# A change to a kernel

A Trainium2 kernel in raw Bass. Each change is traced through the code before it is run; then its result is given, and at the end why.

## The inputs

From the reference program:

~~~python
kernel_name = 'mk_decoder_preln_d1_seqx_r4_6c532a'
~~~

The reference program's inputs, by name, type and shape:

~~~text
x: float32 [16, 128, 512]
ctx_2048: float32 [16, 128, 512]
L0_attn_w_qkv: float32 [512, 1536]
L0_attn_w_proj: float32 [512, 512]
L0_xattn_w: float32 [512]
L0_xattn_u: float32 [512]
L0_ffn_Wg: float32 [8, 512]
L0_ffn_W1: float32 [8, 352, 512]
L0_ffn_W2: float32 [8, 352, 512]
L0_ffn_W3: float32 [8, 512, 352]
~~~

## The kernel

This version passes the check below. Parts that the changes do not touch are left out, as marked.

~~~python
from contextlib import ExitStack
import concourse.bass as bass
from concourse import mybir
F32 = mybir.dt.float32
F32R = mybir.dt.float32r
U32 = mybir.dt.uint32
I32 = mybir.dt.int32
ALU = mybir.AluOpType
ACT = mybir.ActivationFunctionType
AX_X = mybir.AxisListType.X
P = 128
D = 512
KD = D // P
H = 16
HD = D // H
HB = P // HD
NEG = -1e38
EPS = 1e-5
E = 8
FH = 352
KF = 3
W12 = KD * 2 * FH
WE = W12 + KF * D
NS = 40
WQ = WE // 4
SCALE = float(HD) ** -0.5
CONSTS = [("ident", P), ("cos", HD), ("sin", HD), ("iota", P), ("tri", P), ("ones", P), ("mask", P),
          ("thr", 15), ("tok", 32), ("spare", 1)]
def wait_prev(eng, sem, n):
    if isinstance(n, int) and n <= 0:
        return
    eng.wait_ge(sem, n)
def decoder(nc, x, ctxT, w_qkv, w_proj, wkv_wu, wgT, w_moe, consts, x3_dram, out):
    B = x.shape[0] // P
    with ExitStack() as ctx:
        def sb(name, shape, dt=F32):
            return ctx.enter_context(nc.sbuf_tensor(name, shape, dt))
        def ps(name, shape):
            return ctx.enter_context(nc.psum_tensor(name, shape, F32))
        def sem(name):
            return ctx.enter_context(nc.semaphore(name))
        t0 = ps("t0", [P, D])
        vp = ps("vp", [P, D])
        qk_ps = ps("qk_ps", [P, 2, D])
        tp = ps("tp", [P, 2, D])
# ... lines 46 to 53 left out
        wexp = wbig[:].rearrange("p (b s n) -> p b s n", b=2, s=2)
        wraw = sb("wraw", [P, WE])
# ... lines 56 to 88 left out
        o_sb = sb("o_sb", [P, D])
# ... lines 90 to 94 left out
        kn = sb("kn", [P, D])
        kT = sb("kT", [P, D])
# ... lines 97 to 121 left out
        names = """const_in w_tab_in wg_in stats1 mean1 lnv1 rstd1_ok xn_ok xnT_ps xhi xlo q_ps k_ps v_ps
        rope_a rope_b rope_c qk_ok ropeq_read ropek_read v_ok qT_ps kT_ps qT_ok kb_ok zero_ok s_ps
        mx_ok nb_ok exp_ok pt_ps pt_ok pv_ps rinv_ok o_ok oT_ps ohi olo proj_ps x1_ok st2 mv2_ok
        ln2 rs2 kn_ok knT_ps kT_ok vT_in ev_ok tab_ok om_ok kk_ok dm_ok rla rlb ea_ok ez_ok p_ok q_ok ap_ok
        nd_ok lnd rd_ok y_ok yT_ps x2_ok st3 mv3_ok ln3 rs3 x3_ok x3_out ones_ok wsplit_act wsplit_dve
        out_done wlo_ok whi_ok x2_out spare_out x3T_ps x3T_ok sc_ps sc_ok top_ok oh_ok
        ds_ok e12_ok rk_ps sl_ok sel_ok inv_ps tab_set step m_idg m_xg m_xT m_xhi m_xlo m_gu m_silu m_h m_hT
        m_hhi m_hlo m_y m_yok m_sc held held_x held_y""".split()
# ... lines 130 to 136 left out
        def schedule(eng, body):
            for i in range(5):
                body(i, True, i >= 1, i >= 2, i >= 3, i >= 4)
            with eng.Fori(5, B) as i:
                body(i, True, True, True, True, True)
            for i in range(B, B + 4):
                body(i, False, i < B + 1, i < B + 2, i < B + 3, True)
        def slots(eng, body):
            n = eng.value_load(nslot[0:1, 0:1], min_val=E - 3, max_val=NS - 4) + 3
            for k in range(3):
                body(k, True, k >= 1, k >= 2)
            with eng.Fori(3, n) as k:
                body(k, True, True, True)
            body(n, False, True, True)
            body(n + 1, False, False, True)
        def split_next(eng, k, rest):
            code = eng.value_load(tab[0:1, 1, bass.ds(k - 2, 1)], min_val=8, max_val=8 * E + 7)
            for half in range(2):
                with eng.If((code >> half) & 1 == 1):
                    other = (code >> 2) & 1
                    nxt = code >> 3
                    if not rest and half == 0:
                        wait_prev(eng, s["m_y"], k - 2)
                    if not rest:
                        eng.wait_ge(wraw_in[half], 16 * nxt + 16)
                    for q in (2 * half, 2 * half + 1):
                        a = q * WQ
                        hi = wexp[:, bass.ds(other, 1), 0, a:a + WQ].rearrange("p o n -> p (o n)")
                        lo = wexp[:, bass.ds(other, 1), 1, a:a + WQ].rearrange("p o n -> p (o n)")
                        if rest:
                            eng.wait_ge(s["whi_ok"], 4 * nxt + q + 1)
                            nc.vector.tensor_tensor(lo, wraw[:, a:a + WQ], hi.bitcast(F32), ALU.subtract).then_inc(s["wlo_ok"], 1)
                        else:
                            nc.scalar.activation(hi, wraw[:, a:a + WQ], ACT.Copy).then_inc(s["whi_ok"], 1)
        sel_p = wexp[:, 1].rearrange("p s n -> p (s n)")[:, 0:2 * B * P].rearrange("p (a n) -> p a n", n=P)
        sel_v = wexp[:, 1].rearrange("p s n -> p (s n)")[:, 2 * B * P:2 * B * (P + 3 * NS)].rearrange(
            "p (a v n) -> p a v n", v=3, n=NS)
        pos = [0]
        def tmp(*shape):
            n = 1
            for d in shape:
                n *= d
            a = scratch[:, pos[0]:pos[0] + n]
            pos[0] += n
            if len(shape) == 1:
                return a
            names = "abcd"[:len(shape)]
            return a.rearrange(f"p ({' '.join(names)}) -> p {' '.join(names)}", **dict(zip(names, shape)))
# ... lines 185 to 191 left out
        def _(pool):
            def rotate(i, A, Bs, U, C, Ds):
                e = i - 4
                if Ds:
                    pool.wait_ge(s["rd_ok"], e + 1)
                    wait_prev(pool, s["yT_ps"], e)
                    nc.gpsimd.tensor_tensor(yT[:], apq[:, 0, :], rden[:], ALU.mult).then_inc(s["y_ok"], 1)
                if A:
                    for w, read in enumerate(("ropeq_read", "ropek_read")):
                        pool.wait_ge(s["rope_a"], 2 * i + w + 1)
                        pool.wait_ge(s[read], 2 * i + 2)
                        nc.gpsimd.tensor_tensor(qk[:, w, :], qk[:, w, :], rot[:, w, :], ALU.add).then_inc(s["qk_ok"], 1)
# ... lines 204 to 210 left out
            def gather():
                nc.gpsimd.indirect_dma_start(xn[:], None, x3_dram, bass.IndirectOffsetOnAxis(ap=idg[:], axis=0)).then_inc(s["m_xg"], 16)
            pool.wait_ge(s["m_idg"], 1)
            gather()
            def carry(c, sem):
                nc.gpsimd.tensor_tensor(holdp[:, c:c + 1], holdp[:, 2:3], holdp[:, 2:3], ALU.add).then_inc(sem, 1)
            def scatter(j):
                wait_prev(pool, s["held_y"], j)
                pool.wait_ge(s["m_yok"], j + 1)
                carry(1, s["held_y"])
                nc.gpsimd.indirect_dma_start(out, bass.IndirectOffsetOnAxis(ap=ids_out[:], axis=0), o_sb[:], None,
                                             compute_op=ALU.add).then_inc(s["m_sc"], 16)
            def moe(k, X, M1, M2):
                if X:
                    wait_prev(pool, s["held_x"], k)
                    pool.wait_ge(s["m_idg"], k + 2)
                    pool.wait_ge(s["m_xT"], k + 1)
                    carry(0, s["held_x"])
                    gather()
                if M2 and not (isinstance(k, int) and k < 3):
                    scatter(k - 3)
            slots(pool, moe)
# ... lines 233 to 237 left out
        def _(sp):
            sp.dma_start(cst[:], consts).then_inc(s["const_in"], 16)
            xv = x.rearrange("(b t) d -> t b d", t=P)
            sp.dma_start(xres[:, 0:1, :], xv[:, 0:1, :]).then_inc(x_in[0], 16)
            for k in range(KD):
                sp.dma_start(wqkv_raw[:, k, :], w_qkv[k * P:(k + 1) * P, :]).then_inc(wq_in[k], 16)
            sp.dma_start(wproj_raw, w_proj.rearrange("(k p) n -> p k n", p=P)).then_inc(wp_in, 16)
            sp.dma_start(wg_sb[:], wgT).then_inc(s["wg_in"], 16)
            sp.dma_start(wu_in[:], wkv_wu).then_inc(s["w_tab_in"], 16)
            for g, (a, b) in enumerate(groups[1:]):
                sp.dma_start(xres[:, a:b, :], xv[:, a:b, :]).then_inc(x_in[g + 1], 16)
            sp.wait_ge(s["zero_ok"], 1)
            sp.dma_start(x3_dram[B * P:B * P + P, :], o_sb[:]).then_inc(s["spare_out"], 16)
            sp.dma_start(out[B * P:B * P + P, :], o_sb[:]).then_inc(s["spare_out"], 16)
            def load_expert(e):
                for half in range(2):
                    if e > 0:
                        sp.wait_ge(s["wlo_ok"], 4 * (e - 1) + 2 * half + 2)
                    a = 2 * half * WQ
                    sp.dma_start(wraw[:, a:a + 2 * WQ], w_moe[e][:, a:a + 2 * WQ]).then_inc(wraw_in[half], 16)
            def body(i, A, Bs, U, C, Ds):
                if isinstance(i, int) and i == B + 2:
                    load_expert(1)
                if C:
                    c = i - 3
                    wait_prev(sp, s["ev_ok"], c)
                    sp.dma_start(vT[:].rearrange("p (k t) -> p k t", k=KD), ctxT[bass.ds(c, 1)].rearrange("o p k t -> p (o k) t")).then_inc(s["vT_in"], 16)
                if isinstance(i, int) and i == B:
                    sp.wait_ge(s["kT_ps"], B)
                    load_expert(0)
                if Ds:
                    e = i - 4
                    sp.wait_ge(s["x2_ok"], e + 1)
                    sp.dma_start(out[bass.ds(e * P, P), :], xres[:, bass.ds(e, 1), :].rearrange("p o n -> p (o n)")).then_inc(s["x2_out"], 16)
                    sp.wait_ge(s["x3_ok"], e + 1)
                    sp.dma_start(x3_dram[bass.ds(e * P, P), :], x3n[:]).then_inc(s["x3_out"], 16)
            schedule(sp, body)
            for e in range(2, E):
                load_expert(e)
            sp.wait_ge(s["x2_out"], 16 * B)
            sp.wait_ge(s["x3_out"], 16 * B)
        @block.tensor
        def _(pe):
            def three(dst, k, hi, lo, w_hi, w_lo, first, last):
                pe.matmul(dst, hi[:, k, :], w_hi, start=first, stop=False)
                pe.matmul(dst, hi[:, k, :], w_lo, start=False, stop=False)
                return pe.matmul(dst, lo[:, k, :], w_hi, start=False, stop=last)
            def turn(dst, src):
                for k in range(KD):
                    mm = pe.transpose(dst[:, k * P:(k + 1) * P], src[:, k * P:(k + 1) * P], idm)
                return mm
            def project(dst, hi, lo, w_hi, w_lo, a):
                for k in range(KD):
                    mm = three(dst, k, hi, lo, w_hi[:, k, a:a + D], w_lo[:, k, a:a + D], k == 0, k == KD - 1)
                return mm
            pe.wait_ge(s["const_in"], 16)
            def body(i, A, Bs, U, C, Ds):
                t, u, c, e = i - 1, i - 2, i - 3, i - 4
                def score(j):
                    pe.matmul(so[:, j % 2, :], qT[:, j, :], kblk[:, j].rearrange("p r n -> p (r n)"),
                              start=True, stop=True).then_inc(s["s_ps"], 1)
                def turn_prob(j):
                    pe.wait_ge(s["exp_ok"], 4 * t + j + 1)
                    for r in range(HB):
                        mm = pe.transpose(tp[:, j % 2, r * P:(r + 1) * P], prob[:, HB * j + r, :], idm)
                    mm.then_inc(s["pt_ps"], 1)
                def pv(j):
                    for r in range(HB):
                        h = HB * j + r
                        a = (h % 8) * (HD + 1)
                        mm = pe.matmul(so[:, h // 8, a:a + HD + 1], probT[:, h, :], vext[:, h, :], start=True, stop=True)
                    mm.then_inc(s["pv_ps"], 1)
                if C:
                    pe.wait_ge(s["kn_ok"], c + 1)
                    if isinstance(i, int) and i <= 4:
                        pe.wait_ge(s["xlo"], i)
                    else:
                        pe.wait_ge(s["sc_ok"], e)
                    turn(t0[:], kn).then_inc(s["knT_ps"], 1)
                if Bs:
                    pe.wait_ge(s["qk_ok"], 2 * t + 2)
                    wait_prev(pe, s["pt_ok"], 4 * t)
                    turn(tp[:, 0, :], qk[:, 0, :]).then_inc(s["qT_ps"], 1)
                    turn(tp[:, 1, :], qk[:, 1, :]).then_inc(s["kT_ps"], 1)
                if Bs:
                    if isinstance(i, int) and i <= 2:
                        wait_prev(pe, s["v_ok"], t)
                    else:
                        pe.wait_ge(s["x1_ok"], i - 2)
                    project(vp[:], xnT_hi, xnT_lo, wqkv_hi, wqkv_lo, 2 * D).then_inc(s["v_ps"], 1)
                if A:
                    pe.wait_ge(s["xn_ok"], i + 1)
                    if C:
                        pe.wait_ge(s["kT_ok"], c + 1)
                    else:
                        wait_prev(pe, s["xlo"], i)
                    turn(t0[:], xn).then_inc(s["xnT_ps"], 1)
                if Bs:
                    pe.wait_ge(s["qT_ok"], t + 1)
                    pe.wait_ge(s["kb_ok"], 4 * t + 4)
                    wait_prev(pe, s["o_ok"], 2 * t)
                    score(0)
                    score(1)
                if U:
                    pe.wait_ge(s["o_ok"], 2 * u + 2)
                    if Bs:
                        pe.wait_ge(s["v_ok"], t + 1)
                    else:
                        pe.wait_ge(s["x1_ok"], u)
                    turn(vp[:], o_sb).then_inc(s["oT_ps"], 1)
                if A:
                    if isinstance(i, int) and i == 0:
                        pe.wait_ge(s["wsplit_dve"], KD)
                        pe.wait_ge(s["wsplit_act"], KD)
                    pe.wait_ge(s["xhi"], i + 1)
                    pe.wait_ge(s["xlo"], i + 1)
                    wait_prev(pe, s["ropeq_read"], 2 * i)
                    project(qk_ps[:, 0, :], xnT_hi, xnT_lo, wqkv_hi, wqkv_lo, 0).then_inc(s["q_ps"], 1)
                if Bs:
                    pe.wait_ge(s["exp_ok"], 4 * t + 1)
                    score(2)
                    turn_prob(0)
                    pe.wait_ge(s["exp_ok"], 4 * t + 2)
                    score(3)
                    turn_prob(1)
                if Ds:
                    pe.wait_ge(s["y_ok"], e + 1)
                    if A:
                        pe.wait_ge(s["xlo"], i + 1)
                    elif C:
                        pe.wait_ge(s["kT_ok"], c + 1)
                    else:
                        pe.wait_ge(s["sc_ok"], e)
                    turn(t0[:], yT).then_inc(s["yT_ps"], 1)
                if U:
                    if isinstance(i, int) and i == 2:
                        pe.wait_ge(s["wsplit_dve"], KD + 1)
                        pe.wait_ge(s["wsplit_act"], KD + 1)
                    pe.wait_ge(s["ohi"], u + 1)
                    pe.wait_ge(s["olo"], u + 1)
                    project(vp[:], oT_hi, oT_lo, wproj_hi, wproj_lo, 0).then_inc(s["proj_ps"], 1)
                if A:
                    wait_prev(pe, s["ropek_read"], 2 * i)
                for k in range(KD):
                    if A:
                        mm = three(qk_ps[:, 1, :], k, xnT_hi, xnT_lo, wqkv_hi[:, k, D:2 * D], wqkv_lo[:, k, D:2 * D],
                                   k == 0, k == KD - 1)
                        if k == KD - 1:
                            mm.then_inc(s["k_ps"], 1)
                    if Bs and k < 2:
                        if k == 0:
                            pe.wait_ge(s["exp_ok"], 4 * t + 3)
                        pe.wait_ge(s["pt_ok"], 4 * t + k + 1)
                        pv(k)
                if Bs:
                    pe.wait_ge(s["pt_ok"], 4 * t + 1)
                    turn_prob(2)
                    pe.wait_ge(s["pt_ok"], 4 * t + 2)
                    turn_prob(3)
                if Ds:
                    pe.wait_ge(s["x3_ok"], e + 1)
                    turn(t0[:], x3n).then_inc(s["x3T_ps"], 1)
                if Bs:
                    pe.wait_ge(s["pt_ok"], 4 * t + 3)
                    pv(2)
                if Ds:
                    if isinstance(i, int) and i == 4:
                        pe.wait_ge(s["wg_in"], 16)
                    pe.wait_ge(s["x3T_ok"], e + 1)
                    for k in range(KD):
                        mm = pe.matmul(t0[:, 0:E], x3T[:, k * P:(k + 1) * P], wg_sb[:, k, :], start=k == 0, stop=k == KD - 1)
                    mm.then_inc(s["sc_ps"], 1)
                if Bs:
                    pe.wait_ge(s["pt_ok"], 4 * t + 4)
                    pv(3)
            schedule(pe, body)
            pe.wait_ge(s["oh_ok"], 3)
            pe.matmul(t0[:, 0:P], at["tri"], picked, start=True, stop=True)
            pe.matmul(t0[:, P:2 * P], at["ones"], picked, start=True, stop=True).then_inc(s["rk_ps"], 1)
            pe.wait_ge(s["sel_ok"], 2)
            for a in range(2 * B):
                mm = pe.matmul(vp[:, 0:3 * NS], sel_p[:, a, :], sel_v[:, a].rearrange("p v n -> p (v n)"),
                               start=a == 0, stop=a == 2 * B - 1)
            mm.then_inc(s["inv_ps"], 1)
            pe.wait_ge(s["tab_set"], 1)
            def moe(k, X, M1, M2):
# ... lines 424 to 428 left out
                if M2:
                    pe.wait_ge(s["m_h"], k - 1)
                    wait_prev(pe, s["m_hlo"], k - 2)
                    for f in range(KF):
                        n = min(P, FH - f * P)
                        mm = pe.transpose(vp[0:n, f * P:(f + 1) * P], hsb[:, f * P:f * P + n], idm)
                    mm.then_inc(s["m_hT"], 1)
                if X:
                    pe.wait_ge(s["m_xg"], 16 * (k + 1))
                    wait_prev(pe, s["m_xlo"], k)
                    turn(t0[:], xn).then_inc(s["m_xT"], 1)
                if M1:
                    pe.wait_ge(s["wlo_ok"], 4 * need)
                    pe.wait_ge(s["m_xlo"], k)
                    wait_prev(pe, s["m_h"], k - 1)
                    for g in range(2):
                        for f in range(KD):
                            a = f * 2 * FH + g * FH
                            w_hi = wexp[:, bass.ds(par1, 1), 0, a:a + FH].rearrange("p o n -> p (o n)")
                            w_lo = wexp[:, bass.ds(par1, 1), 1, a:a + FH].rearrange("p o n -> p (o n)")
                            mm = three(qk_ps[:, g, 0:FH], f, xnT_hi, xnT_lo, w_hi, w_lo, f == 0, f == KD - 1)
                    mm.then_inc(s["m_gu"], 1)
                if M2:
                    pe.wait_ge(s["m_hlo"], k - 1)
                    wait_prev(pe, s["m_yok"], k - 2)
                    for f in range(KF):
                        n = min(P, FH - f * P)
                        a = W12 + f * D
                        w_hi = wexp[0:n, bass.ds(par2, 1), 0, a:a + D].rearrange("p o n -> p (o n)")
                        w_lo = wexp[0:n, bass.ds(par2, 1), 1, a:a + D].rearrange("p o n -> p (o n)")
                        mm = three(tp[:, 0, :], f, oT_hi[0:n], oT_lo[0:n], w_hi, w_lo, f == 0, f == KF - 1)
                    mm.then_inc(s["m_y"], 1)
            slots(pe, moe)
        @block.scalar
        def _(act):
            nc.scalar.preload_act_table_set("natural_log_exp_and_others")
            for k in range(KD):
                act.wait_ge(wq_in[k], 16)
                nc.scalar.activation(wqkv_hi[:, k, :], wqkv_raw[:, k, :], ACT.Copy).then_inc(s["wsplit_act"], 1)
            act.wait_ge(wp_in, 16)
            nc.scalar.activation(wproj_hi, wproj_raw, ACT.Copy).then_inc(s["wsplit_act"], 1)
            for g, (a, b) in enumerate(groups):
                act.wait_ge(s["mean1"], b)
                nc.scalar.activation(ln1[:, a:b], mv1[:, a:b, 1], ACT.Ln, bias=eps_c[:, 0:1]).then_inc(s["lnv1"], 1)
                act.wait_ge(s["lnv1"], g + 1)
                nc.scalar.activation(rstd1[:, a:b], ln1[:, a:b], ACT.Exp, scale=-0.5).then_inc(s["rstd1_ok"], 1)
            def body(i, A, Bs, U, C, Ds):
                t, u, c, e = i - 1, i - 2, i - 3, i - 4
                def exps(j):
                    act.wait_ge(s["nb_ok"], 4 * t + j + 1)
                    wait_prev(act, s["pt_ps"], 4 * t + j - 3 if not isinstance(t, int) or t > 0 else 0)
                    for r in range(HB):
                        h = HB * j + r
                        a = nc.scalar.activation(prob[:, h, :], so[:, j % 2, r * P:(r + 1) * P], ACT.Exp,
                                                 bias=nb[:, h:h + 1], scale=SCALE)
                    a.then_inc(s["exp_ok"], 1)
                def take_prob(j):
                    act.wait_ge(s["pt_ps"], 4 * t + j + 1)
                    wait_prev(act, s["pv_ps"], 4 * t if not isinstance(t, int) or t > 0 else 0)
                    nc.scalar.activation(probT[:, HB * j:HB * j + HB, :].rearrange("p h n -> p (h n)"),
                                         tp[:, j % 2, :], ACT.Copy).then_inc(s["pt_ok"], 1)
                def take_o():
                    act.wait_ge(s["oT_ps"], u + 1)
                    wait_prev(act, s["proj_ps"], u)
                    nc.scalar.activation(oT_hi[:].rearrange("p k n -> p (k n)"), vp[:], ACT.Copy).then_inc(s["ohi"], 1)
                if C:
                    act.wait_ge(s["knT_ps"], c + 1)
                    wait_prev(act, s["kk_ok"], c)
                    nc.scalar.activation(kT[:], t0[:], ACT.Copy).then_inc(s["kT_ok"], 1)
                if U and not Bs:
                    take_o()
                    for q in range(4):
                        if q % 2 == 0:
                            act.wait_ge(wraw_in[q // 2], 16)
                        nc.scalar.activation(wexp[:, 0, 0, q * WQ:(q + 1) * WQ], wraw[:, q * WQ:(q + 1) * WQ],
                                             ACT.Copy).then_inc(s["whi_ok"], 1)
                if Bs:
                    act.wait_ge(s["kT_ps"], t + 1)
                    if isinstance(i, int) and i == 1:
                        act.wait_ge(s["zero_ok"], 1)
                    for r in range(HB):
                        nc.scalar.activation(kblk[HD * r:HD * r + HD, :, r, :],
                                             tp[HD * r:HD * r + HD, 1, :].rearrange("p (k n) -> p k n", k=KD),
                                             ACT.Copy).then_inc(s["kb_ok"], 1)
                if Bs:
                    act.wait_ge(s["v_ps"], t + 1)
                    wait_prev(act, s["pv_ps"], 4 * t)
                    nc.scalar.activation(vext[:, :, 0:HD], vp[:].rearrange("p (h d) -> p h d", h=H),
                                         ACT.Copy).then_inc(s["v_ok"], 1)
                if A:
                    act.wait_ge(s["xnT_ps"], i + 1)
                    wait_prev(act, s["v_ps"], i)
                    nc.scalar.activation(xnT_hi[:].rearrange("p k n -> p (k n)"), t0[:], ACT.Copy).then_inc(s["xhi"], 1)
                if C:
                    act.wait_ge(s["dm_ok"], c + 1)
# ... lines 524 to 527 left out
                if Bs:
                    exps(1)
                if U and Bs:
                    take_o()
                if Bs:
# ... lines 533 to 546 left out
                    act.wait_ge(s["rla"], c + 1)
                    nc.scalar.activation(ea[:], relu[:, 0:2, :], ACT.Exp, scale=-1.0).then_inc(s["ea_ok"], 1)
                if Bs:
                    exps(3)
                if Ds:
                    act.wait_ge(s["mv3_ok"], e + 1)
                    nc.scalar.activation(rstd3[:, 0:1], mv3[:, 1:2], ACT.Ln, bias=eps_c[:, 0:1]).then_inc(s["ln3"], 1)
                    act.wait_ge(s["ln3"], e + 1)
                    nc.scalar.activation(rstd3[:, 1:2], rstd3[:, 0:1], ACT.Exp, scale=-0.5).then_inc(s["rs3"], 1)
                if U:
                    act.wait_ge(s["mv2_ok"], u + 1)
                    nc.scalar.activation(rstd2[:, 0:1], mv2[:, 1:2], ACT.Ln, bias=eps_c[:, 0:1]).then_inc(s["ln2"], 1)
                    act.wait_ge(s["ln2"], u + 1)
                    nc.scalar.activation(rstd2[:, 1:2], rstd2[:, 0:1], ACT.Exp, scale=-0.5).then_inc(s["rs2"], 1)
                if Bs:
                    take_prob(2)
                if Bs:
                    take_prob(3)
                if Ds:
                    act.wait_ge(s["x3T_ps"], e + 1)
                    wait_prev(act, s["sc_ps"], e)
                    if C:
                        act.wait_ge(s["ez_ok"], c + 1)
                    nc.scalar.activation(x3T, t0[:], ACT.Copy).then_inc(s["x3T_ok"], 1)
                if C:
                    act.wait_ge(s["nd_ok"], c + 1)
                    wait_prev(act, s["y_ok"], c)
                    nc.scalar.activation(rden[:], apq[:, 1, :], ACT.Ln).then_inc(s["lnd"], 1)
                    act.wait_ge(s["lnd"], c + 1)
                    nc.scalar.activation(rden[:], rden[:], ACT.Exp, scale=-1.0).then_inc(s["rd_ok"], 1)
            schedule(act, body)
            act.wait_ge(s["ds_ok"], 1)
            nc.scalar.activation(e12, ds12, ACT.Exp).then_inc(s["e12_ok"], 1)
            act.wait_ge(s["tab_set"], 1)
            def moe(k, X, M1, M2):
                if M2:
                    act.wait_ge(s["m_hT"], k - 1)
                    wait_prev(act, s["m_y"], k - 2)
                    nc.scalar.activation(oT_hi[:, 0:KF, :].rearrange("p k n -> p (k n)"), vp[:, 0:KF * P],
                                         ACT.Copy).then_inc(s["m_hhi"], 1)
                    split_next(act, k, False)
                if M1:
# ... lines 589 to 591 left out
                if X:
                    act.wait_ge(s["m_xT"], k + 1)
                    wait_prev(act, s["m_gu"], k)
                    nc.scalar.activation(xnT_hi[:].rearrange("p k n -> p (k n)"), t0[:], ACT.Copy).then_inc(s["m_xhi"], 1)
            slots(act, moe)
        @block.vector
        def _(dve):
            v = nc.vector
            v.memset(eps_c[:], EPS)
            for tile in (kblk, omax, pq, o_sb):
                v.memset(tile[:], 0.0)
            v.memset(vext[:, :, HD:HD + 1], 1.0).then_inc(s["zero_ok"], 1)
            dve.wait_ge(s["zero_ok"], 1)
            for g, (lo, hi) in enumerate(groups):
# ... lines 606 to 610 left out
                if g == 0:
                    for k in range(KD):
                        dve.wait_ge(s["wsplit_act"], k + 1)
                        v.tensor_tensor(wqkv_lo[:, k, :], wqkv_raw[:, k, :], wqkv_hi[:, k, :].bitcast(F32),
                                        ALU.subtract).then_inc(s["wsplit_dve"], 1)
                    dve.wait_ge(s["wsplit_act"], KD + 1)
                    v.tensor_tensor(wproj_lo, wproj_raw, wproj_hi.bitcast(F32),
                                    ALU.subtract).then_inc(s["wsplit_dve"], 1)
            dve.wait_ge(s["w_tab_in"], 16)
            v.tensor_copy(wtab[:, 0], wu_in[:, 0, :].rearrange("p (k o) -> p k o", o=1).broadcast_to([P, KD, P])).then_inc(s["tab_ok"], 1)
# ... lines 621 to 626 left out
            def normalise(dst, src, mean, rstd):
                return v.tensor_scalar(dst, src, mean, rstd, ALU.subtract, ALU.mult)
            def top(a, b):
                dve.wait_ge(s["sc_ok"], b)
                for tile in range(a, b):
                    v.max(top8[:, tile, :], sc_all[:, tile, :]).then_inc(s["top_ok"], 1)
                for tile in range(a, b):
                    dve.wait_ge(s["top_ok"], tile + 1)
                    v.max_index(idx8[:, tile, :], top8[:, tile, :], sc_all[:, tile, :]).then_inc(s["step"], 1)
            def body(i, A, Bs, U, C, Ds):
                t, u, c, e = i - 1, i - 2, i - 3, i - 4
                def maxes(j):
                    dve.wait_ge(s["s_ps"], 4 * t + j + 1)
                    v.tensor_reduce(mx[:, HB * j:HB * j + HB], so[:, j % 2, :].rearrange("p (r n) -> p r n", r=HB),
                                    AX_X, ALU.max).then_inc(s["mx_ok"], 1)
                    dve.wait_ge(s["mx_ok"], 4 * t + j + 1)
                    v.tensor_scalar(nb[:, HB * j:HB * j + HB], mx[:, HB * j:HB * j + HB], -SCALE, None,
                                    ALU.mult).then_inc(s["nb_ok"], 1)
                def rope(w, ready, read):
                    dve.wait_ge(s[ready], i + 1)
                    wait_prev(dve, s["qk_ok"], 2 * i)
                    src = qk_ps[:, w, :].rearrange("p (h d) -> p h d", h=H)
                    cosb = cos_sb.rearrange("p (o d) -> p o d", o=1).broadcast_to([P, H, HD])
                    v.tensor_tensor(rot[:, w, :].rearrange("p (h d) -> p h d", h=H), src, cosb,
                                    ALU.mult).then_inc(s["rope_a"], 1)
                    s4 = qk_ps[:, w, :].rearrange("p (h d two) -> p h d two", h=H, two=2)
                    d4 = qk[:, w, :].rearrange("p (h d two) -> p h d two", h=H, two=2)
                    for a in range(2):
                        sn = sin_sb.rearrange("p (o d two) -> p o d two", o=1, two=2)[:, :, :, a].broadcast_to([P, H, HD // 2])
                        v.tensor_tensor(d4[:, :, :, a], s4[:, :, :, 1 - a], sn, ALU.mult).then_inc(s[read], 1)
                if A:
                    if isinstance(i, int):
                        dve.wait_ge(s["rstd1_ok"], sum(i >= a for a, b in groups))
                    elif A:
                        dve.wait_ge(s["rstd1_ok"], len(groups))
                    wait_prev(dve, s["xnT_ps"], i)
                    normalise(xn[:], xres[:, bass.ds(i, 1), :].rearrange("p o n -> p (o n)"), mv1[:, bass.ds(i, 1), 0], rstd1[:, bass.ds(i, 1)]).then_inc(s["xn_ok"], 1)
                if Bs:
                    dve.wait_ge(s["qT_ps"], t + 1)
                    v.tensor_copy(qT[:].rearrange("p k n -> p (k n)"), tp[:, 0, :]).then_inc(s["qT_ok"], 1)
                def rest_o():
                    dve.wait_ge(s["ohi"], u + 1)
                    v.tensor_tensor(oT_lo[:].rearrange("p k n -> p (k n)"), vp[:],
                                    oT_hi[:].rearrange("p k n -> p (k n)").bitcast(F32), ALU.subtract).then_inc(s["olo"], 1)
                if U and not Bs:
                    rest_o()
                if C:
                    dve.wait_ge(s["kT_ok"], c + 1)
                    v.tensor_tensor_scan(omax[:, 1:], wtab[:, 0].rearrange("p k n -> p (k n)"), kT[:], 0.0, ALU.add, ALU.max).then_inc(s["om_ok"], 1)
                    v.tensor_tensor(kk[:], kT[:].rearrange("p (o n) -> p o n", o=1).broadcast_to([P, 2, D]),
                                    wtab[:].rearrange("p a k n -> p a (k n)"), ALU.subtract).then_inc(s["kk_ok"], 1)
                    dve.wait_ge(s["om_ok"], c + 1)
                    dve.wait_ge(s["kk_ok"], c + 1)
                    v.tensor_tensor(kk[:], omax[:, 0:D].rearrange("p (o n) -> p o n", o=1).broadcast_to([P, 2, D]),
                                    kk[:], ALU.subtract).then_inc(s["dm_ok"], 1)
                if A:
                    dve.wait_ge(s["xhi"], i + 1)
                    v.tensor_tensor(xnT_lo[:].rearrange("p k n -> p (k n)"), t0[:],
                                    xnT_hi[:].rearrange("p k n -> p (k n)").bitcast(F32), ALU.subtract).then_inc(s["xlo"], 1)
                if Bs:
                    maxes(0)
                    maxes(1)
                if A:
                    rope(0, "q_ps", "ropeq_read")
                if U and Bs:
                    rest_o()
                if Bs:
                    maxes(2)
                    maxes(3)
                if Ds:
                    xr = xres[:, bass.ds(e, 1), :].rearrange("p o n -> p (o n)")
                    dve.wait_ge(s["yT_ps"], e + 1)
                    v.tensor_tensor(xr, xr, t0[:], ALU.add).then_inc(s["x2_ok"], 1)
                    dve.wait_ge(s["x2_ok"], e + 1)
                    v.memset(hold[:], 0.0)
                    v.bn_stats(bst3[:], xr).then_inc(s["st3"], 1)
                    dve.wait_ge(s["st3"], e + 1)
                    v.memset(hold[:], 0.0)
                    v.bn_aggr(mv3[:], bst3[:]).then_inc(s["mv3_ok"], 1)
                if isinstance(i, int) and i == B + 2:
                    top(0, B - 2)
                if isinstance(i, int) and i == B + 3:
                    top(B - 2, B - 1)
                if C:
                    ez4 = ez[:].rearrange("p (a b) n -> p a b n", b=2)
                    dve.wait_ge(s["ez_ok"], c + 1)
                    dve.wait_ge(s["vT_in"], 16 * (c + 1))
                    v.tensor_tensor(ez4[:, :, 0, :], ez4[:, :, 1, :],
                                    vT[:].rearrange("p (o n) -> p o n", o=1).broadcast_to([P, 2, D]), ALU.mult).then_inc(s["ev_ok"], 1)
                if U and not Bs:
                    for q in range(4):
                        dve.wait_ge(s["whi_ok"], q + 1)
                        v.tensor_tensor(wexp[:, 0, 1, q * WQ:(q + 1) * WQ], wraw[:, q * WQ:(q + 1) * WQ],
                                        wexp[:, 0, 0, q * WQ:(q + 1) * WQ].bitcast(F32), ALU.subtract).then_inc(s["wlo_ok"], 1)
                if U:
                    xu = xres[:, bass.ds(u, 1), :].rearrange("p o n -> p (o n)")
                    dve.wait_ge(s["proj_ps"], u + 1)
                    v.tensor_tensor(xu, xu, vp[:], ALU.add).then_inc(s["x1_ok"], 1)
                    dve.wait_ge(s["x1_ok"], u + 1)
                    v.memset(hold[:], 0.0)
                    v.bn_stats(bst2[:], xu).then_inc(s["st2"], 1)
                    dve.wait_ge(s["st2"], u + 1)
                    v.memset(hold[:], 0.0)
                    v.bn_aggr(mv2[:], bst2[:]).then_inc(s["mv2_ok"], 1)
                if C:
                    dve.wait_ge(s["ea_ok"], c + 1)
                    v.tensor_tensor_scan(pq[:, 1, 1:], ea[:, 0, :], ez[:, 1, :], 0.0, ALU.mult, ALU.add).then_inc(s["q_ok"], 1)
                if Ds:
                    dve.wait_ge(s["rs3"], e + 1)
                    wait_prev(dve, s["x3_out"], 16 * e)
                    normalise(x3n[:], xr, mv3[:, 0:1], rstd3[:, 1:2]).then_inc(s["x3_ok"], 1)
                if C:
                    dve.wait_ge(s["ev_ok"], c + 1)
                    v.tensor_tensor_scan(pq[:, 0, 1:], ea[:, 0, :], ez[:, 0, :], 0.0, ALU.mult, ALU.add).then_inc(s["p_ok"], 1)
                if U:
                    dve.wait_ge(s["rs2"], u + 1)
                    wait_prev(dve, s["knT_ps"], u)
                    normalise(kn[:], xu, mv2[:, 0:1], rstd2[:, 1:2]).then_inc(s["kn_ok"], 1)
                if A:
                    rope(1, "k_ps", "ropek_read")
# ... lines 747 to 753 left out
                if Ds:
                    dve.wait_ge(s["sc_ps"], e + 1)
                    v.tensor_scalar(sc_all[:, bass.ds(e, 1), :].rearrange("p o n -> p (o n)"), t0[:, 0:E], 0.0, None,
                                    ALU.add).then_inc(s["sc_ok"], 1)
                if Bs:
                    for half in range(2):
# ... lines 760 to 762 left out
                        dve.wait_ge(s["rinv_ok"], 2 * t + half + 1)
                        wait_prev(dve, s["oT_ps"], t)
                        if isinstance(i, int) and i == 1:
                            dve.wait_ge(s["spare_out"], 32)
                        v.tensor_tensor(o_sb[:, half * D // 2:(half + 1) * D // 2].rearrange("p (h d) -> p h d", h=8),
                                        ov[:, :, 0:HD],
                                        rinv[:, 8 * half:8 * half + 8].rearrange("p (h o) -> p h o", o=1).broadcast_to([P, 8, HD]),
                                        ALU.mult).then_inc(s["o_ok"], 1)
            schedule(dve, body)
            nstep = [0]
            def then(ins):
                nstep[0] += 1
                ins.then_inc(s["step"], 1)
                dve.wait_ge(s["step"], nstep[0])
            top(B - 1, B)
            nstep[0] += B
            dve.wait_ge(s["top_ok"], B)
            v.tensor_tensor(ds12, top8[:, :, 1], top8[:, :, 0], ALU.subtract).then_inc(s["ds_ok"], 1)
            dve.wait_ge(s["step"], nstep[0])
            then(v.tensor_copy(idxf, idx8[:, :, 0:2].rearrange("p b k -> p k b")))
# ... lines 783 to 798 left out
            v.tensor_copy(vals[:, :, 1], phi[:].bitcast(F32))
            then(v.tensor_tensor(vals[:, :, 2], pkf, phi[:].bitcast(F32), ALU.subtract))
            dve.wait_ge(s["rk_ps"], 1)
            tot, cum, cmp, cnt, last, first = tmp(E, B), tmp(E, B), tmp(E, B - 1), tmp(E), tmp(E), tmp(E)
            then(v.tensor_copy(tot, t0[:, P:2 * P].rearrange("p (b e) -> p e b", e=E)))
            then(v.tensor_tensor_scan(cum.rearrange("p e b -> p (e b)"), at["mask"], tot.rearrange("p e b -> p (e b)"),
                                      0.0, ALU.mult, ALU.add))
# ... lines 806 to 808 left out
            then(v.tensor_scalar(cnt, cnt, 1.0, None, ALU.add))
            then(v.tensor_tensor_scan(last, at["ones"][:, 0:E], cnt, 0.0, ALU.mult, ALU.add))
            then(v.tensor_tensor(first, last, cnt, ALU.subtract))
            then(v.tensor_tensor(cum, cum, tot, ALU.subtract))
            then(v.tensor_scalar(first, first, float(P), None, ALU.mult))
            then(v.tensor_tensor(cum, cum, first.rearrange("p (e o) -> p e o", o=1).broadcast_to([P, E, B]), ALU.add))
            sl, pr, row = tmp(B, E), tmp(2, B * E), tmp(2 * B)
            then(v.tensor_tensor(sl, t0[:, 0:P].rearrange("p (b e) -> p b e", e=E), cum.rearrange("p e b -> p b e"), ALU.add))
            then(v.tensor_tensor(pr, oh.rearrange("p a b e -> p a (b e)"),
                                 sl.rearrange("p b e -> p (b e)").rearrange("p (o n) -> p o n", o=1).broadcast_to([P, 2, B * E]), ALU.mult))
# ... lines 819 to 836 left out
            then(v.tensor_tensor(sc, at["iota"][:, 0:NS].rearrange("p (n o) -> p n o", o=1).broadcast_to([P, NS, E]),
                                 last.rearrange("p (o e) -> p o e", o=1).broadcast_to([P, NS, E]), ALU.is_ge))
            then(v.tensor_reduce(es, sc, AX_X, ALU.add))
            v.memset(prev[:, 0:1], 1.0)
            v.memset(prev[:, NS:NS + 1], 1.0)
            then(v.tensor_tensor(prev[:, 1:NS], es[:, 1:NS], es[:, 0:NS - 1], ALU.subtract))
            half2, more, odd, own = tmp(NS), tmp(NS), tmp(NS), tmp(NS)
            v.tensor_copy(tab[:, 0, :], es)
# ... lines 845 to 871 left out
            def moe(k, X, M1, M2):
                if M2:
                    dve.wait_ge(s["m_hhi"], k - 1)
                    v.tensor_tensor(oT_lo[:, 0:KF, :].rearrange("p k n -> p (k n)"), vp[:, 0:KF * P],
                                    oT_hi[:, 0:KF, :].rearrange("p k n -> p (k n)").bitcast(F32), ALU.subtract).then_inc(s["m_hlo"], 1)
                    split_next(dve, k, True)
                if M1:
# ... lines 879 to 881 left out
                if X:
                    dve.wait_ge(s["m_xhi"], k + 1)
                    v.tensor_tensor(xnT_lo[:].rearrange("p k n -> p (k n)"), t0[:],
                                    xnT_hi[:].rearrange("p k n -> p (k n)").bitcast(F32), ALU.subtract).then_inc(s["m_xlo"], 1)
                if X:
                    dve.wait_ge(s["m_xg"], 16 * (k + 2))
                    v.tensor_scalar(idg[:], ids_sb[:, bass.ds(k + 2, 1)], 0.0, None, ALU.add).then_inc(s["m_idg"], 1)
                if M2:
                    dve.wait_ge(s["m_y"], k - 1)
                    wait_prev(dve, s["m_sc"], 16 * (k - 2))
                    v.tensor_scalar(ids_out[:], ids_sb[:, bass.ds(k - 2, 1)], 0.0, None, ALU.add)
                    v.tensor_scalar(o_sb[:], tp[:, 0, :], w_sb[:, bass.ds(k - 2, 1)], None, ALU.mult).then_inc(s["m_yok"], 1)
            slots(dve, moe)
def kernel(**inputs):
# ... lines 896 to 899 left out
    T, DM, HW = 128, 512, 32
    a = {n: np.ascontiguousarray(v) for n, v in inputs.items()}
    NB = a["x"].shape[0]
# ... lines 903 to 906 left out
    NE, FF, KB = a["L0_ffn_W1"].shape[0], a["L0_ffn_W1"].shape[1], DM // 128
# ... lines 908 to 917 left out
    consts = {
        "ident": np.eye(128), "cos": np.repeat(np.cos(angle), 2, axis=-1), "sin": sin, "iota": col(row),
        "tri": np.triu(np.ones((128, 128)), 1), "ones": np.ones((128, 128)),
        "mask": col(np.tile(np.arange(NB) > 0, NE)), "thr": col(128 * np.arange(1, NB)),
        "tok": row[:, None] + 1 + 128 * np.tile(np.arange(NB), 2)[None, :], "spare": NB * T + 1 + row[:, None],
# ... lines 923 to 933 left out
    args = [nc.dram_tensor(n, v.shape, mybir.dt.from_np(v.dtype), kind="ExternalInput").ap() for n, v in arrays.items()]
    x3 = nc.dram_tensor("x3n_rows", (NB * T + 128, DM), F32).ap()
    out = nc.dram_tensor("y_out", (NB * T + 128, DM), F32, kind="ExternalOutput").ap()
# ... lines 937 to 940 left out
~~~

## The check

Each version is built for the chip and then run in the instruction-level simulator with its race detector on. The run must end, and the outputs must be finite and agree with the reference within bounds. A version can fail by a data race, a semaphore race, a deadlock, NaN or inf, wrong values, a read of memory that it has not written, or a refusal by the build. The simulator fills memory that was never written with NaN and refuses most reads of bytes that still belong to an earlier tile.

## Change 1, to the kernel above

~~~diff
--- before.py
+++ after.py
@@ -256,8 +256,6 @@
                     a = 2 * half * WQ
                     sp.dma_start(wraw[:, a:a + 2 * WQ], w_moe[e][:, a:a + 2 * WQ]).then_inc(wraw_in[half], 16)
             def body(i, A, Bs, U, C, Ds):
-                if isinstance(i, int) and i == B + 2:
-                    load_expert(1)
                 if C:
                     c = i - 3
                     wait_prev(sp, s["ev_ok"], c)
@@ -272,7 +270,7 @@
                     sp.wait_ge(s["x3_ok"], e + 1)
                     sp.dma_start(x3_dram[bass.ds(e * P, P), :], x3n[:]).then_inc(s["x3_out"], 16)
             schedule(sp, body)
-            for e in range(2, E):
+            for e in range(1, E):
                 load_expert(e)
             sp.wait_ge(s["x2_out"], 16 * B)
             sp.wait_ge(s["x3_out"], 16 * B)
@@ -307,13 +305,25 @@
                         a = (h % 8) * (HD + 1)
                         mm = pe.matmul(so[:, h // 8, a:a + HD + 1], probT[:, h, :], vext[:, h, :], start=True, stop=True)
                     mm.then_inc(s["pv_ps"], 1)
-                if C:
+                def turn_kn(c):
                     pe.wait_ge(s["kn_ok"], c + 1)
-                    if isinstance(i, int) and i <= 4:
-                        pe.wait_ge(s["xlo"], i)
+                    if isinstance(i, int) and i > B:
+                        pe.wait_ge(s["pt_ok"], 4 * B)
+                        pe.wait_ge(s["kT_ok"], c)
+                        turn(tp[:, 0, :], kn).then_inc(s["knT_ps"], 1)
                     else:
-                        pe.wait_ge(s["sc_ok"], e)
-                    turn(t0[:], kn).then_inc(s["knT_ps"], 1)
+                        if isinstance(i, int) and i <= 4:
+                            pe.wait_ge(s["xlo"], i)
+                        else:
+                            pe.wait_ge(s["sc_ok"], e)
+                        turn(t0[:], kn).then_inc(s["knT_ps"], 1)
+                last = isinstance(i, int) and i == B + 1
+                if last:
+                    pe.wait_ge(s["o_ok"], 2 * u + 2)
+                    pe.wait_ge(s["x1_ok"], u)
+                    turn(vp[:], o_sb).then_inc(s["oT_ps"], 1)
+                if C and not (isinstance(i, int) and i == B + 2):
+                    turn_kn(c)
                 if Bs:
                     pe.wait_ge(s["qk_ok"], 2 * t + 2)
                     wait_prev(pe, s["pt_ok"], 4 * t)
@@ -338,12 +348,9 @@
                     wait_prev(pe, s["o_ok"], 2 * t)
                     score(0)
                     score(1)
-                if U:
+                if U and not last:
                     pe.wait_ge(s["o_ok"], 2 * u + 2)
-                    if Bs:
-                        pe.wait_ge(s["v_ok"], t + 1)
-                    else:
-                        pe.wait_ge(s["x1_ok"], u)
+                    pe.wait_ge(s["v_ok"], t + 1)
                     turn(vp[:], o_sb).then_inc(s["oT_ps"], 1)
                 if A:
                     if isinstance(i, int) and i == 0:
@@ -364,7 +371,7 @@
                     pe.wait_ge(s["y_ok"], e + 1)
                     if A:
                         pe.wait_ge(s["xlo"], i + 1)
-                    elif C:
+                    elif Bs:
                         pe.wait_ge(s["kT_ok"], c + 1)
                     else:
                         pe.wait_ge(s["sc_ok"], e)
@@ -376,6 +383,8 @@
                     pe.wait_ge(s["ohi"], u + 1)
                     pe.wait_ge(s["olo"], u + 1)
                     project(vp[:], oT_hi, oT_lo, wproj_hi, wproj_lo, 0).then_inc(s["proj_ps"], 1)
+                if last:
+                    turn_kn(B - 1)
                 if A:
                     wait_prev(pe, s["ropek_read"], 2 * i)
                 for k in range(KD):
@@ -487,14 +496,17 @@
                     wait_prev(act, s["pv_ps"], 4 * t if not isinstance(t, int) or t > 0 else 0)
                     nc.scalar.activation(probT[:, HB * j:HB * j + HB, :].rearrange("p h n -> p (h n)"),
                                          tp[:, j % 2, :], ACT.Copy).then_inc(s["pt_ok"], 1)
+                def take_kT(c):
+                    act.wait_ge(s["knT_ps"], c + 1)
+                    wait_prev(act, s["kk_ok"], c)
+                    nc.scalar.activation(kT[:], tp[:, 0, :] if isinstance(i, int) and i > B else t0[:],
+                                         ACT.Copy).then_inc(s["kT_ok"], 1)
                 def take_o():
                     act.wait_ge(s["oT_ps"], u + 1)
                     wait_prev(act, s["proj_ps"], u)
                     nc.scalar.activation(oT_hi[:].rearrange("p k n -> p (k n)"), vp[:], ACT.Copy).then_inc(s["ohi"], 1)
-                if C:
-                    act.wait_ge(s["knT_ps"], c + 1)
-                    wait_prev(act, s["kk_ok"], c)
-                    nc.scalar.activation(kT[:], t0[:], ACT.Copy).then_inc(s["kT_ok"], 1)
+                if C and not (isinstance(i, int) and i == B + 2):
+                    take_kT(c)
                 if U and not Bs:
                     take_o()
                     for q in range(4):
@@ -562,6 +574,8 @@
                     take_prob(2)
                 if Bs:
                     take_prob(3)
+                if isinstance(i, int) and i == B + 1:
+                    take_kT(B - 1)
                 if Ds:
                     act.wait_ge(s["x3T_ps"], e + 1)
                     wait_prev(act, s["sc_ps"], e)
@@ -679,6 +693,15 @@
                     dve.wait_ge(s["kk_ok"], c + 1)
                     v.tensor_tensor(kk[:], omax[:, 0:D].rearrange("p (o n) -> p o n", o=1).broadcast_to([P, 2, D]),
                                     kk[:], ALU.subtract).then_inc(s["dm_ok"], 1)
+                def first_rest(quarters):
+                    for q in quarters:
+                        dve.wait_ge(s["whi_ok"], q + 1)
+                        v.tensor_tensor(wexp[:, 0, 1, q * WQ:(q + 1) * WQ], wraw[:, q * WQ:(q + 1) * WQ],
+                                        wexp[:, 0, 0, q * WQ:(q + 1) * WQ].bitcast(F32), ALU.subtract).then_inc(s["wlo_ok"], 1)
+                if isinstance(i, int) and i == B + 2:
+                    first_rest((0, 1))
+                if isinstance(i, int) and i == B + 3:
+                    first_rest((2, 3))
                 if A:
                     dve.wait_ge(s["xhi"], i + 1)
                     v.tensor_tensor(xnT_lo[:].rearrange("p k n -> p (k n)"), t0[:],
@@ -713,11 +736,6 @@
                     dve.wait_ge(s["vT_in"], 16 * (c + 1))
                     v.tensor_tensor(ez4[:, :, 0, :], ez4[:, :, 1, :],
                                     vT[:].rearrange("p (o n) -> p o n", o=1).broadcast_to([P, 2, D]), ALU.mult).then_inc(s["ev_ok"], 1)
-                if U and not Bs:
-                    for q in range(4):
-                        dve.wait_ge(s["whi_ok"], q + 1)
-                        v.tensor_tensor(wexp[:, 0, 1, q * WQ:(q + 1) * WQ], wraw[:, q * WQ:(q + 1) * WQ],
-                                        wexp[:, 0, 0, q * WQ:(q + 1) * WQ].bitcast(F32), ALU.subtract).then_inc(s["wlo_ok"], 1)
                 if U:
                     xu = xres[:, bass.ds(u, 1), :].rearrange("p o n -> p (o n)")
                     dve.wait_ge(s["proj_ps"], u + 1)
~~~

### Trace

**Step 1. The hunks.**
- SP body and tail: `load_expert(1)` moves from i = B+2 to after the schedule (wraw, wraw_in, wlo_ok).
- PE: `turn_kn(c)`; for i > B it writes `tp[:, 0, :]` instead of t0. `last` (i = B+1) puts the o_sb turn (vp) first. C at B+2 skips its turn.
- PE: the later U turn excludes `last` and always waits v_ok.
- PE: before the yT turn into t0, `elif C` becomes `elif Bs`.
- PE: `turn_kn(B - 1)` follows the B+1 projection.
- ACT: `take_kT(c)` reads tp0 for i > B. It is skipped at B+2, and a second one runs at B+1 after the take_prob places.
- DVE: the lo half of expert 0 moves from B+1 to B+2 (quarters 0, 1) and B+3 (2, 3).

**Step 2. Flags and counts.** The tail of `schedule` gives i=B: Bs, U, C, Ds; B+1: U, C, Ds; B+2: C, Ds; B+3: Ds. For i ≤ B, including i = 0..4 and every Fori trip, `turn_kn` takes its else branch with the old waits. `U and not last` covers i=2..B, where Bs is true, so v_ok t+1 is the old branch. In knT_ps, i=3..B give B-2, the first B+1 turn gives B-1 and the second gives B. ACT has B-2 kT copies to i=B and two at B+1, so kT_ok ends at B. DVE's C at B+2 (c=B-1) waits kT_ok B. The counts agree, and source banks match because both sides test i > B.

**Step 3. Is tp bank 0 free for the first kn turn?** Its last users are DVE's qT copy at i=B and ACT's probability copies j=0, 2. PE waited `qT_ok` t+1 = B at i=B. The new `pt_ok` wait is 4·B, exactly the last take_prob(3) with t=B-1: 4(B-1)+4. ACT issues its copies in strict FIFO and all four increments are on the copies themselves. The bank is free.

**Step 4. Second kn turn into tp0.** It waits kT_ok c with c=B-1. That value comes from take_kT(B-2), which read tp0. The PE write and the ACT read of this bank cannot overlap. The next tp0 write is in moe, after `tab_set`; DVE set that after waiting kT_ok B at B+2. No PSUM collision arises here.

**Step 5. kn and kT contents.** DVE at B+1 writes kn for u=B-1 after knT_ps B-1, so the first turn has read the old kn. The second turn waits kn_ok B. ACT then overwrites kT only after knT_ps B and `wait_prev(act, s["kk_ok"], c)` = B-1. kk_ok B-1 is DVE's subtraction at B+1, issued after the scan that also reads kT; the VectorE queue is strict FIFO. This is one earlier trip but the same handshake.

**Step 6. t0 without the kT_ok wait.** At i=B, `elif Bs` waits kT_ok c+1 = B-2, covering the kn turn made there into t0. At B+1 no kn goes to t0; PE waits sc_ok e = B-3, the count after DVE's read at i=B (e=B-4). At B+2 it waits sc_ok B-2, and at B+3 B-1. Each covers the prior routing read. The x3n turn still waits x3_ok, which DVE issues after reading t0 for x2. Closed.

**Step 7. vp at B+1.** The early o_sb turn waits o_ok 2B and x1_ok B-1, the read of the i=B projection. ACT reads by oT_ps B, DVE by ohi B, and the projection waits ohi and olo B. Nothing else writes vp between.

**Step 8. Can the new order at B+1 deadlock?** PE: o turn, kn(B-2), yT turn, project, kn(B-1). ACT first waits knT_ps B-1, then oT_ps B, both already issued by PE without any ACT work of B+1. The second kn turn needs kn_ok B, hence rs2 B. ACT issues rs2 before `take_kT(B - 1)`. DVE's other waits ahead of kn are yT_ps, ez_ok, vT_in, proj_ps, ea_ok, rs3, x3_out. ea_ok and rs3 are issued by ACT earlier in the body. ez_ok's producer is left out; the printed ea_ok line and its surroundings place no need on take_kT. The next ACT waits, x3T_ps and nd_ok, come from PE after kn(B-1) and from DVE after kn. y_ok B-2 needs rd_ok B-2 from i=B. No cycle is visible.

**Step 9. Orders the old kn turn carried silently.** At B+2 it waited sc_ok, so dm_ok used to imply that PE had finished with x3T, whose storage is left out. Is that order lost if x3T shares memory with relu or kk? DVE itself waited sc_ps B-2 at the end of B+1, before its B+2 kk and dm writes, so dm_ok still carries it. The old kT_ok B also implied that ACT had finished rden for B-2. DVE's B+2 Ds waits yT_ps B-1, which follows y_ok B-1 and rd_ok B-1, before the apq region of the body in the left-out lines. The reads of B+1 that produce ea lie before the new take_kT. Closed on the printed lines.

**Step 10. Expert 0 and wraw.** ACT still writes whi at B+1 after oT_ps B, so PE has issued the last V projection earlier in its in-order stream. DVE at B+2 waits whi_ok 1, 2 and at B+3 waits 3, 4, all issued at B+1. Those waits carry ACT's wraw_in waits. DVE makes wlo_ok 1..4 in order.

SP's `load_expert(1)` waits wlo_ok 2 and 4, so each half of wraw is overwritten after both its readers. SP is past its own B+2 and B+3 stores by then, and DVE at those trips waits for nothing that expert 1 loads. load_expert(2) waits 6 and 8, produced by split_next once wraw_in reaches 32. Each wraw_in increment is still separated by a wlo_ok wait. PE's wexp read waits `wlo_ok` 4·need. The delayed lo write cannot be read early. Order holds.

**Step 11. Build rules.** ACT may read tp0 (fp32 PSUM) and write SBUF. PE transposes write one 2 KiB bank of 512 fp32. The name `last` in body does not touch the parameter of `three`, and `turn_kn(c)` and `take_kT(c)` bind their own c. No memory is added. moe, body and kernel are partly left out and are not judged.

**Step 12. Forecast.** The riskiest access is the second kn turn into tp0 and the kT overwrite behind it. kT_ok B-1 closes the first and kk_ok B-1 the second. The remaining risk is an unseen alias. The version is expected to pass.

Verdict before the run: it passes the check (chance of passing: 90 in 100).

### Result

The version passed the check.

## Why change 1 passed

A near version deadlocked:

~~~text
DeadlockException: Deadlock detected!
simulate(): machine quiescent with 31 timeline(s) still parked — deadlock:
  Core 0: SP waits for DVE, DVE waits for SP.
  The program has branches, so an instruction said to be still to come may never run.
  Core 0: SP is stuck at I-309 (DMACopy, kerne
~~~

From that version to this one:

~~~diff
--- before.py
+++ after.py
@@ -257,6 +257,4 @@
                     sp.dma_start(wraw[:, a:a + 2 * WQ], w_moe[e][:, a:a + 2 * WQ]).then_inc(wraw_in[half], 16)
             def body(i, A, Bs, U, C, Ds):
-                if isinstance(i, int) and i == B + 2:
-                    load_expert(1)
                 if C:
                     c = i - 3
@@ -273,5 +271,5 @@
                     sp.dma_start(x3_dram[bass.ds(e * P, P), :], x3n[:]).then_inc(s["x3_out"], 16)
             schedule(sp, body)
-            for e in range(2, E):
+            for e in range(1, E):
                 load_expert(e)
             sp.wait_ge(s["x2_out"], 16 * B)
~~~

The easiest place to break is the load of expert 1 on SP's queue. The code decides it: an engine program stops at its first unmet wait, and `load_expert(1)` waits for `wlo_ok` 2 and then 4. Change 1 moves `first_rest((2, 3))`, which makes counts 3 and 4, to DVE's i = B+3.

In the near version SP meets `load_expert(1)` at the top of i = B+2, ahead of that trip's `vT` load. DVE at B+2 has c = B-1 and waits `dve.wait_ge(s["vT_in"], 16 * (c + 1))`, that is 16·B, which only that later load completes. DVE cannot reach B+3, so SP cannot get count 4. This matches "SP waits for DVE, DVE waits for SP"; the stuck `DMACopy` I-309 is likely the second half of the `wraw` load, since the part of the message shown names no semaphore or buffer.

In this version the tail loop `for e in range(1, E):` stands after `schedule(sp, body)`. SP has then issued the last `vT` load and the B+2 and B+3 stores, so DVE can reach all four quarters. The waits inside `load_expert` still keep each half of `wraw` until its readers finish.

In the kernel before the change the early load was safe because DVE made all four counts at B+1, under `if U and not Bs:`.

On a chip. No chip run of this version is shown, and a pass in the simulator leaves that open.

The trace in hindsight. The forecast was right. Step 10 decided it, placing `load_expert(1)` behind SP's B+2 and B+3 stores and finding that DVE there needs nothing from expert 1. It did not name the `vT` load or the `vT_in` wait, the link that closes the near version's cycle, and step 12 ranked the second kn turn as riskiest instead.

Step 8 is false in "DVE's other waits ahead of kn are yT_ps, ez_ok, vT_in, proj_ps, ea_ok, rs3, x3_out": `kT_ok` B-1 and `ohi` B, among others, also stand ahead. ACT makes both early in B+1, so the conclusion survives.

Steps 8 and 9 rested partly on left-out lines around `ez_ok` and the `x3T` storage; the pass settles those doubts for the simulator only.

To carry over. When a producer's increments move to a later trip, check every in-order queue that waits for them, and what it still has to issue behind that wait for the producer to get there; here, SP's `vT` load behind `wlo_ok` 4.
